# A change to a kernel

A Trainium2 kernel in Tile. Each change is traced through the code before it is run; then its result is given, and at the end why.

## The inputs

From the reference program:

~~~python
kernel_name = 'mk_adaln_attn_ffn_d1_seqx_r4_d3fd16'
~~~

The reference program's inputs, by name, type and shape:

~~~text
x: float32 [4, 512, 512]
fside_BxSxS_0: float32 [4, 512, 512]
cond_512: float32 [4, 128]
L0_cond_w: float32 [512]
L0_cond_u: float32 [512]
L0_attn_W_qkvz: float32 [12288, 512]
L0_attn_W_ba: float32 [64, 512]
L0_attn_conv_w: float32 [8192, 4]
L0_attn_dt_bias: float32 [32]
L0_attn_A_log: float32 [32]
L0_attn_norm_w: float32 [128]
L0_attn_W_out: float32 [512, 4096]
L0_cond2_w: float32 [512]
L0_cond2_u: float32 [512]
L0_ffn_weight: float32 [512, 512]
L0_ffn_bias: float32 [512]
~~~

## The kernel

This version passes the check below. Parts that the changes do not touch are left out, as marked.

~~~python
from contextlib import ExitStack
import concourse.bass as bass
import concourse.tile as tile
from concourse import mybir
from concourse.masks import make_identity
from concourse._compat import with_exitstack
F32 = mybir.dt.float32
I32 = mybir.dt.int32
AF = mybir.ActivationFunctionType
ALU = mybir.AluOpType
AX = mybir.AxisListType
PSUM = bass.MemoryType.PSUM
P = 128
# ... lines 14 to 20 stand in the diff
    shape[axis] = n
    return ap.to_broadcast(shape)
def backwards(ap):
    (ps, pn), (fs, fn) = ap.ap
    return bass.AP(ap.tensor, ap.offset + fs * (fn - 1), [[ps, pn], [-fs, fn]])
@with_exitstack
def kernel_body(
    ctx: ExitStack,
    tc: tile.TileContext,
    x: bass.AP,
    fside: bass.AP,
    cond: bass.AP,
# ... lines 33 to 46 left out
):
    nc = tc.nc
    B, S, D = x.shape
    HV = A_log.shape[0]
    HQ = HV // 2
    HD = norm_w.shape[0]
    KT = D // P
    NC = S // P
# ... lines 55 to 62 left out
    V, A, G, T, Q = (InOrder(e) for e in (nc.vector, nc.scalar, nc.gpsimd, nc.tensor, nc.sync))
    NB = P // BS
    NM = 2 * NC
    NU = B * HQ
    const = ctx.enter_context(tc.tile_pool(name="const", bufs=1))
    dram = ctx.enter_context(tc.tile_pool(name="dram", bufs=1, space=bass.MemoryType.DRAM))
    pp = ctx.enter_context(tc.tile_pool(name="pp", bufs=1, space=PSUM))
    banks = {"pp": 2, "pj": 3, "inv": 1, "st": 2}
    def bank(tag, name):
        return pp.tile([P, 512], F32, tag=tag, name=name, bufs=banks[tag])
    ident = const.tile([P, P], F32, name="ident")
# ... lines 74 to 90 left out
    for what, op in (("d", ALU.is_gt), ("t", ALU.is_ge)):
# ... lines 92 to 100 left out
    for i in range(2):
        t = const.tile([P, NM, P], F32, name=f"inv_t{i}")
        G.memset(t, 0.0)
        inv_t.append(t)
        t = const.tile([2 * BS, NM, 3 * BS], F32, name=f"inv_n{i}")
        G.memset(t, 0.0)
        inv_n.append(t)
    wu = const.tile([P, 4, KT], F32, name="wu")
    for n, v in enumerate((w1, w2, u1, u2)):
        Q.dma_start(out=wu[:, n, :], in_=v.rearrange("(n p) -> p n", p=P))
    alog = const.tile([P, HV], F32, name="alog")
    Q.dma_start(out=alog, in_=A_log.partition_broadcast(P))
    dtb = const.tile([P, HV], F32, name="dtb")
# ... lines 114 to 140 stand in the diff
    wosc = dram.tile([HQ, 2, P, D], F32, name="wosc")
    NG = (NU + GROUP - 1) // GROUP
    gsc = dram.tile([B, HQ, NC * 2 * P], F32, name="gsc")
    blocks_m = dram.tile([NG, GROUP, NB, NM, BS, BS], F32, name="blocks_m")
    blocks_n = dram.tile([NG, GROUP, NB, NM, BS, BS], F32, name="blocks_n")
    blocks_t = dram.tile([NG, GROUP, NB, NM, BS, BS], F32, name="blocks_t")
# ... lines 147 to 153 stand in the diff
        sp = main.enter_context(tc.tile_pool(name="sp", bufs=1))
        u1p = main.enter_context(tc.tile_pool(name="u1", bufs=1))
        u2p = main.enter_context(tc.tile_pool(name="u2", bufs=2))
        sm = main.enter_context(tc.tile_pool(name="sm", bufs=4))
        xT, cT, beta, gsum, eg = {}, {}, {}, {}, {}
# ... lines 159 to 176 stand in the diff
            d = slice(w["cb"] * P, (w["cb"] + 1) * P)
            Q.dma_start(out=raw, in_=src[w["b"], :, d].rearrange("(c p) d -> p c d", p=P))
            w["raw_" + what] = raw
        def turn_slice(w, what):
            ps = w["ps_" + what] = bank("pj", f"ps_{what}_{w['name']}")
            for c in range(NC):
                T.transpose(ps[:, c * P : (c + 1) * P], w["raw_" + what][:, c, :], ident)
        def wkv_start(n, b, cb, homes=None):
            w = {"n": n, "b": b, "cb": cb, "name": f"{n}_{b}_{cb}"}
            def tile_of(what):
                pool, tag = (homes or {}).get(what, (wkp, what))
                return pool.tile([P, S], F32, tag=tag, name=f"{what}_{w['name']}")
            w["tile"] = tile_of
            if n == 0 and cb == 0:
                xT[b] = bp.tile([P, KT, S], F32, tag="xT", name=f"xT_{b}")
                cT[b] = bp.tile([P, KT, S], F32, tag="cT", name=f"cT_{b}")
            return w
# ... lines 194 to 196 left out
        def wkv_bound(w):
            n, cb, k = w["n"], w["cb"], w["k"]
            w["ek"] = w["tile"]("ek")
            V.tensor_scalar_min(w["ek"], k, 30.0)
            w["d"] = w["tile"]("d")
            V.tensor_scalar(w["d"], k, wu[:, 2 + n, cb : cb + 1], 30.0, ALU.add, ALU.min)
        def wkv_exp(w):
            A.activation(w["ek"], w["ek"], AF.Exp)
            A.activation(w["d"], w["d"], AF.Exp)
        def wkv_x(w):
            if w["n"] == 0:
                b, cb = w["b"], w["cb"]
                A.activation(cT[b][:, cb], w["ps_x"], AF.Exp, scale=-1.0)
                A.copy(xT[b][:, cb], w["ps_x"])
        def wkv_mix(w):
            w["ekv"] = w["tile"]("ekv")
            G.tensor_tensor(w["ekv"], w["ek"], w["k"], ALU.mult)
            G.tensor_tensor(w["d"], w["d"], w["ek"], ALU.subtract)
        def wkv_scan(w, what, back):
            n, b, cb = w["n"], w["b"], w["cb"]
            dec = decay[:, n, cb, b : b + 1].to_broadcast([P, S])
            src = w["ek" if what == "d" else "ekv"]
# ... lines 219 to 227 left out
        def wkv_sum(w, what):
# ... lines 229 to 244 left out
            V.scalar_tensor_tensor(dst, num, scale[:, b : b + 1], w["df"], ALU.mult, ALU.mult)
            if n == 1:
                Q.dma_start(out=base2[b, cb], in_=num)
        def gates_product(g):
            b = g["b"]
            ps = bank("pj", f"ps_ba_{b}")
            ba = ps[:, : NC * 2 * HV].rearrange("p (c o) -> p c o", c=NC)
            for c in range(NC):
                for k in range(KT):
                    T.matmul(
                        ba[:, c, :], lhsT=cT[b][:, k, c * P : (c + 1) * P],
                        rhs=wbaT[:, k, :], start=(k == 0), stop=(k == KT - 1),
                    )
            g["ba"] = ps[:, : NC * 2 * HV].rearrange("p (c q f r) -> p c q f r", c=NC, f=2, r=2)
# ... lines 259 to 275 left out
        def gates_series(g):
# ... lines 277 to 292 left out
        def gates_sum(g):
            n = NC * HV
            ps = g["ps"] = bank("pj", f"ps_g_{g['b']}")
            flat = g["y"].rearrange("p c h -> p (c h)")
            for i, lhsT in enumerate((tri_le, tri_gt, ones)):
                T.matmul(ps[:, i * n : (i + 1) * n], lhsT=lhsT, rhs=flat, start=True, stop=True)
        def gates_keep(g):
            b, n, ps = g["b"], NC * HV, g["ps"]
            eg[b] = bp.tile([P, 3, NC, HV], F32, tag="eg", name=f"eg_{b}")
            A.activation(eg[b].rearrange("p a c h -> p (a c h)"), ps[:, : 3 * n], AF.Exp)
            gsum[b] = bp.tile([P, 2, NC, HV], F32, tag="gsum", name=f"gsum_{b}")
            sums = gsum[b].rearrange("p s c h -> p s (c h)")
            A.copy(sums[:, 0], ps[:, :n])
            V.tensor_scalar_mul(sums[:, 1], ps[:, :n], -1.0)
            g["flat"] = wkp.tile([P, S], F32, tag="ekv", name=f"sp_f_{b}")
            V.tensor_copy(
                g["flat"][:, :n].rearrange("p (q c r) -> p q c r", q=HQ, c=NC),
                gsum[b][:, 0].rearrange("p c (q r) -> p q c r", r=2),
            )
        def gates_turn(g):
            g["pt"] = bank("pj", f"ps_gt_{g['b']}")
            T.transpose(g["pt"][: NC * HV, :P], g["flat"][:, : NC * HV], ident)
        def gates_rows(g):
            b, n = g["b"], NC * HV
# ... lines 317 to 326 stand in the diff
            u[f"w{r}"] = w
            part = u[f"wpart{r}"] = w[:, :, P:] if r == 5 else w[:, :, :P]
            if b:
                Q.dma_start(out=part, in_=wsc[hq, r].rearrange("p (k o) -> p k o", k=KT))
                return
            raw = u[f"wraw{r}"] = ld.tile([P, D], F32, tag="raw", name=f"wraw_{n}_{r}")
            row = hq * SLAB + r * P
            Q.dma_start(out=raw, in_=W_qkvz[row : row + P, :])
        def slab_turn(n, r):
            b, hq, u = unit(n)
            if b == 0:
                ps = u[f"wps{r}"] = bank("pj", f"ps_w_{n}_{r}")
                for k in range(KT):
                    T.transpose(
                        ps[:, k * P : (k + 1) * P], u[f"wraw{r}"][:, k * P : (k + 1) * P], ident
                    )
        def slab_end(n, r):
            b, hq, u = unit(n)
            if b == 0:
                part = u[f"wpart{r}"]
                A.copy(part, u[f"wps{r}"].rearrange("p (k o) -> p k o", k=KT))
                if B > 1:
                    Q.dma_start(out=wsc[hq, r].rearrange("p (k o) -> p k o", k=KT), in_=part)
        def out_start(n, h):
# ... lines 351 to 355 left out
            raw = u[f"woraw{h}"] = ld.tile([P, KT, P], F32, tag="raw", name=f"woraw_{n}_{h}")
            f = (2 * hq + h) * HD
            Q.dma_start(out=raw, in_=W_out[:, f : f + HD].rearrange("(n p) f -> p n f", p=P))
        def out_turn(n, h):
# ... lines 360 to 364 left out
        def out_end(n, h):
# ... lines 366 to 370 left out
        def project(n, r, half):
            b, hq, u = unit(n)
            if half == 0:
                u[f"pp{r}"] = bank("pp", f"ps_p_{n}_{r}")
            for k in (2 * half, 2 * half + 1):
                T.matmul(
                    u[f"pp{r}"], lhsT=u[f"w{r}"][:, k, :], rhs=cT[b][:, k, :], start=(k == 0),
                    stop=(k == KT - 1),
                )
        def tap(n, r, back):
            b, hq, u = unit(n)
            blk = (hq, HQ + hq, 2 * HQ + 2 * hq, 2 * HQ + 2 * hq + 1)[r]
            ps = u[f"pp{r}"]
            if back == 0:
                u[f"y{r}"] = y = u2p.tile([P, S], F32, tag="y", name=f"y_{n}_{r}")
                A.activation(y, ps, AF.Copy, scale=cw[:, blk, 3:4])
                return
            y = u[f"y{r}"]
            V.scalar_tensor_tensor(
                y[:, back:], ps[:, : S - back], cw[:, blk, 3 - back : 4 - back], y[:, back:],
                ALU.mult, ALU.add,
            )
        def taps(n, r):
            for back in (1, 2, 3):
# ... lines 395 to 401 stand in the diff
            b, hq, u = unit(n)
            sq = u[f"sq{r}"] = u2p.tile([P, S], F32, tag="y", name=f"sq_{n}_{r}")
            A.activation(sq, u[f"x{r}"], AF.Square)
        def norms(n, r):
            b, hq, u = unit(n)
            ps = bank("pj", f"pss_{n}_{r}")
            u[f"pss{r}"] = ps[:, :NC]
            for c in range(NC):
                T.matmul(
                    ps[:, c : c + 1], lhsT=u[f"sq{r}"][:, c * P : (c + 1) * P],
                    rhs=ones[:, 0:1], start=True, stop=True,
                )
        def root_start(v, n, name):
            y = sm.tile([P, n], F32, tag=f"rs_y{n}", name=f"rs_y_{name}")
            t = sm.tile([P, n], F32, tag=f"rs_t{n}", name=f"rs_t_{name}")
            V.tensor_single_scalar(t.bitcast(I32), v.bitcast(I32), 1, ALU.logical_shift_right)
            V.tensor_scalar(
                y.bitcast(I32), t.bitcast(I32), -1.0, float(0x5F3759DF), ALU.mult, ALU.add
            )
            return v, y, t
        def root(v, y, t):
            for _ in range(3):
                G.tensor_tensor(t, y, y, ALU.mult)
                G.tensor_tensor(t, t, v, ALU.mult)
                G.tensor_scalar(t, t, -0.5, 1.5, ALU.mult, ALU.add)
                G.tensor_tensor(y, y, t, ALU.mult)
        def gap_load(n, what):
            b, hq, u = unit(n)
            pool, tag = {"d": (mp, "M"), "t": (u2p, "at")}[what]
            dk = u[what] = pool.tile([P, NM, P], F32, tag=tag, name=f"dk{what}_{n}")
            Q.dma_start(
                out=dk.rearrange("p m t -> p (m t)"), in_=gsc[b, hq].partition_broadcast(P)
            )
        def gap_mask(n, what):
            dk = units[n][what]
            G.tensor_tensor(dk, dk, bc(far[what], 1, NM), ALU.add)
        def gap_exp(n, what, part):
            b, hq, u = unit(n)
            dk = u[what]
            sign = 0 if what == "d" else 1
            for m in range(part * NM // 2, (part + 1) * NM // 2):
                A.activation(
                    dk[:, m, :], dk[:, m, :], AF.Exp, scale=2.0 * sign - 1.0,
                    bias=gsum[b][:, sign, m // 2, 2 * hq + m % 2 : 2 * hq + m % 2 + 1],
                )
        def key_norm(n):
            b, hq, u = unit(n)
# ... lines 449 to 470 stand in the diff
        def key_matrix(n, part):
            b, hq, u = unit(n)
            M = u["d"]
            for c in (2 * part, 2 * part + 1):
                for h in range(2):
                    m = 2 * c + h
                    V.scalar_tensor_tensor(
                        M[:, m, :], u["kk"][:, c, :], u["nbr"][:, c, h : h + 1], M[:, m, :],
                        ALU.mult, ALU.mult,
                    )
        def key_blocks(n):
            M = units[n]["d"]
            g, i = divmod(n, GROUP)
            for d in range(NB):
                at = slice(d * BS, (d + 1) * BS)
                Q.dma_start(
                    out=blocks_m[g, i, d].rearrange("m i j -> i m j"), in_=M[at, :, at]
                )
        ROWS = "u d m i j -> (u d m) (i j)"
        group = {}
        def group_size(g):
            return min(GROUP, NU - g * GROUP) * NB * NM
        def group_load(g):
            size = group_size(g)
            L = group[g] = sp.tile([P, BS, BS], F32, tag="L", name=f"L_{g}")
# ... lines 496 to 512 stand in the diff
            A.copy(Lt[:size], L[:size].rearrange("p i j -> p j i"))
            for there, t in ((blocks_n, L), (blocks_t, Lt)):
                Q.dma_start(
                    out=there[g].rearrange(ROWS)[:size],
                    in_=t[:size].rearrange("p i j -> p (i j)"),
                )
        b0, b1, b2, b3 = (slice(d * BS, (d + 1) * BS) for d in range(NB))
        lo, hi = slice(0, 2 * BS), slice(2 * BS, 4 * BS)
        def inverse_load(n):
            b, hq, u = unit(n)
            Tt, Tn = u["Tt"], u["Tn"] = inv_t[n % 2], inv_n[n % 2]
            g, i = divmod(n, GROUP)
# ... lines 525 to 533 left out
        def by_matrix(name):
            return bank("inv", name).rearrange("p (m t) -> p m t", m=NM)
        def inverse_1(n):
            b, hq, u = unit(n)
            M, Tt = u["d"], u["Tt"]
            ps = u["i"] = by_matrix(f"ps_i_{n}")
            for to, up, dn in ((b0, b0, b1), (b1, b2, b3)):
                for m in range(NM):
                    T.matmul(
                        ps[to, m, :BS], lhsT=M[dn, m, up], rhs=Tt[dn, m, dn], start=True, stop=True
# ... lines 544 to 550 stand in the diff
            Tn, nv = u["Tn"], u["nv"]
            ps = u["i"] = by_matrix(f"ps_j_{n}")
            for to, at, col in ((b0, b0, b0), (b2, b1, b2)):
                for m in range(NM):
                    T.matmul(
                        ps[to, m, :BS], lhsT=Tn[at, m, col], rhs=nv[at, m, :], start=True, stop=True
                    )
            for m in range(NM):
                T.matmul(
                    ps[b1, m, :BS], lhsT=nv[b0, m, :], rhs=Tn[b0, m, b0], start=True, stop=True
                )
        def inverse_2_end(n):
# ... lines 563 to 567 left out
        def inverse_3(n):
# ... lines 569 to 575 left out
        def inverse_3_end(n):
# ... lines 577 to 589 left out
        def turn(n, r):
# ... lines 591 to 595 left out
        def turn_end(n, r):
            b, hq, u = unit(n)
            ps = u[f"turn{r}"]
            if r == 1:
                kt = u["kt"] = u1p.tile([P, NC, P], F32, tag="kt", name=f"kt_{n}")
                A.copy(kt.rearrange("p c d -> p (c d)"), ps)
                return
            if r == 2:
                u["vb"] = u2p.tile([P, NC, 2, HD], F32, tag="vb", name=f"vb_{n}")
            for c in range(NC):
                A.activation(
                    u["vb"][:, c, r - 2, :], ps[:, c * P : (c + 1) * P], AF.Copy,
                    scale=u["br"][:, c, r - 2 : r - 1],
# ... lines 609 to 615 stand in the diff
        def queries_end(n, part):
            b, hq, u = unit(n)
            two = u["t"][:, 4 * part : 4 * part + 4].rearrange("p (c h) t -> p c h t", c=2)
            V.tensor_tensor(two, bc(u["kq"][:, 2 * part : 2 * part + 2], 2, 2), two, ALU.mult)
        def query_norm(n):
            b, hq, u = unit(n)
            u["qe"] = sm.tile([P, NC], F32, tag="qe", name=f"qe_{n}")
            V.tensor_scalar(
                u["qe"], u["pss0"], HD * EPS, float(HD) * HD * EPS * EPS, ALU.mult, ALU.add
            )
        def z_product(n, j, half):
# ... lines 627 to 636 left out
        def z_silu(n, j):
            b, hq, u = unit(n)
            if j == 0:
                u["nz"] = u1p.tile([P, NC, 2, HD], F32, tag="nz", name=f"nz_{n}")
# ... lines 641 to 643 left out
        def factor(n, what, c, h):
            b, hq, _ = unit(n)
            return eg[b][:, what, c, 2 * hq + h : 2 * hq + h + 1]
        def chunk_r(n, c):
# ... lines 648 to 660 left out
        def chunk_q_end(n, c):
# ... lines 662 to 667 left out
        def chunk_w(n, c):
# ... lines 669 to 676 left out
        def chunk_w_end(n, c):
# ... lines 678 to 686 left out
        def chunk_t(n, c):
# ... lines 688 to 699 left out
        def chunk_t_end(n, c):
# ... lines 701 to 704 left out
            if c < NC - 1:
                new = u2p.tile([P, 2, HD], F32, tag="state", name=f"state_{n}_{c}")
                if c:
                    for h in range(2):
                        V.scalar_tensor_tensor(
                            new[:, h, :], u["state"][:, h, :], factor(n, 2, c, h),
                            u["pst"][:, h, :], ALU.mult, ALU.add,
                        )
                else:
                    V.tensor_copy(new, u["pst"][:, 0:2, :])
                u["state"] = new
            if c:
                V.tensor_tensor(u["o"][:, c], u["po"][:, 0:2, :], u["qs"], ALU.add)
            else:
                V.tensor_copy(u["o"][:, c], u["po"][:, 0:2, :])
# ... lines 720 to 726 stand in the diff
        def out_norm(n):
            b, hq, u = unit(n)
            V.scalar_tensor_tensor(u["ms"], u["ms"], 1.0 / HD, bc(u["qe"], 2, 2), ALU.mult, ALU.add)
            u["oroot"] = root_start(u["ms"].rearrange("p c h -> p (c h)"), 2 * NC, f"o_{n}")
        def out_root(n):
            root(*units[n]["oroot"])
        def out_scale(n, h):
# ... lines 734 to 745 left out
        def head_end(n, h):
            b, hq, u = unit(n)
            if h == 0:
                u["hT"] = u1p.tile([P, 2, S], F32, tag="hT", name=f"hT_{n}")
            A.copy(u["hT"][:, h, :], u["ps_h"])
        def out_product(n, db):
            b, hq, u = unit(n)
            ps = u[f"out{db}"] = bank("pj", f"ps_out_{n}_{db}")
            for h in range(2):
                T.matmul(
                    ps, lhsT=u[f"wo{h}"][:, db * P : (db + 1) * P], rhs=u["hT"][:, h, :],
                    start=(h == 0), stop=(h == 1),
                )
        def out_add(n, db):
            b, hq, u = unit(n)
            V.tensor_tensor(xT[b][:, db], xT[b][:, db], u[f"out{db}"], ALU.add)
            if db == KT - 1:
                if hq == HQ - 1:
                    Q.dma_start(out=x1[b], in_=xT.pop(b))
                del units[n]
# ... lines 766 to 898 stand in the diff
                inverse_load(1)
                for f, *rest in later:
                    f(rest[0], *rest[1:])
    with tc.tile_pool(name="fin", bufs=1) as fin, tc.tile_pool(name="fin2", bufs=2) as fin2:
        bias = fin.tile([1, D], F32, name="bias")
        nc.sync.dma_start(out=bias, in_=ffn_b.unsqueeze(0))
        bwT = fin.tile([P, KT, D], F32, name="bwT")
        for n in range(KT):
            w = fin2.tile([P, D], F32, tag="fw", name=f"fw_{n}")
            nc.sync.dma_start(out=w, in_=ffn_w[n * P : (n + 1) * P, :])
            ab = fin2.tile([P, D], F32, tag="fa", name=f"fa_{n}")
# ... lines 910 to 923 left out
            cb_ = fin2.tile([P, KT, S], F32, tag="cb", name=f"cb_{b}")
# ... lines 925 to 956 left out
    arrays, args = {}, []
# ... lines 958 to 961 left out
    for i, (shape, dtype) in enumerate(_OUTS):
# ... lines 963 to 969 left out
~~~

## The check

Each version is built for the chip and then run in the instruction-level simulator with its race detector on. The run must end, and the outputs must be finite and agree with the reference within bounds. A version can fail by a data race, a semaphore race, a deadlock, NaN or inf, wrong values, a read of memory that it has not written, or a refusal by the build. The simulator fills memory that was never written with NaN and refuses most reads of bytes that still belong to an earlier tile. Tile gives a tile its slot at its first write; tiles of one tag take their slots in the order in which the code first writes them, while other ready work may be reordered; a deadlock over slots is found when the kernel is built.

## Change 1, to the kernel above

~~~diff
--- before.py
+++ after.py
@@ -14,7 +14,7 @@
 EPS = 1e-6
 BS = 32
 GROUP = 4
-AHEAD = 5
+AHEAD = 6
 def bc(ap, axis, n):
     ap = ap.unsqueeze(axis)
     shape = list(ap.shape)
@@ -114,27 +114,6 @@
     Q.dma_start(out=dtb, in_=dt_bias.partition_broadcast(P))
     nw = const.tile([P, 1], F32, name="nw")
     Q.dma_start(out=nw, in_=norm_w.rearrange("(p o) -> p o", o=1))
-    tf = const.tile([P, B], F32, name="tf")
-    with tc.tile_pool(name="tcond", bufs=1) as tp:
-        tcond = tp.tile([P, B, cond.shape[1]], F32, name="tcond")
-        Q.dma_start(out=tcond, in_=cond.partition_broadcast(P))
-        V.tensor_reduce(tf, tcond, AX.X, ALU.add)
-    A.activation(tf, tf, AF.Exp, scale=-1.0)
-    V.tensor_scalar_add(tf, tf, 1.0)
-    V.reciprocal(tf, tf)
-    half_tf = const.tile([P, B], F32, name="half_tf")
-    V.tensor_scalar(half_tf, tf, 0.5, 0.5, ALU.mult, ALU.add)
-    scale = const.tile([P, B], F32, name="scale")
-    V.tensor_scalar(scale, tf, 0.2, 0.8, ALU.mult, ALU.add)
-    ew = const.tile([P, 2, KT], F32, name="ew")
-    A.activation(ew, wu[:, 0:2, :], AF.Exp)
-    A.activation(ew, ew, AF.Exp, scale=-1.0)
-    decay = const.tile([P, 2, KT, B], F32, name="decay")
-    for n in range(2):
-        V.tensor_tensor(decay[:, n], bc(ew[:, n, :], 2, B), bc(half_tf, 1, KT), ALU.mult)
-    nea = const.tile([P, HV], F32, name="nea")
-    A.activation(nea, alog, AF.Exp)
-    V.tensor_scalar_mul(nea, nea, -1.0)
     base2 = dram.tile([B, KT, P, S], F32, name="base2")
     x1 = dram.tile([B, P, KT, S], F32, name="x1")
     wsc = dram.tile([HQ, SLAB // P, P, KT * P], F32, name="wsc")
@@ -147,7 +126,7 @@
     with ExitStack() as main:
         bp = main.enter_context(tc.tile_pool(name="bp", bufs=2))
         wkp = main.enter_context(tc.tile_pool(name="wk", bufs=1))
-        ld = main.enter_context(tc.tile_pool(name="ld", bufs=3))
+        ld = main.enter_context(tc.tile_pool(name="ld", bufs=4))
         wp = main.enter_context(tc.tile_pool(name="wp", bufs=1))
         kp = main.enter_context(tc.tile_pool(name="kp", bufs=AHEAD + 2))
         mp = main.enter_context(tc.tile_pool(name="mp", bufs=AHEAD + 1))
@@ -159,18 +138,40 @@
         units = {}
         def unit(n):
             return (*divmod(n, HQ), units.setdefault(n, {}))
-        wba_raw = ld.tile([2 * HV, D], F32, tag="raw", name="wba_raw")
-        Q.dma_start(out=wba_raw, in_=W_ba)
-        wbaT = wp.tile([P, KT, 2 * HV], F32, name="wbaT")
-        ps = bank("pj", "ps_wba")
-        for k in range(KT):
-            T.transpose(
-                ps[:, k * 2 * HV : (k + 1) * 2 * HV], wba_raw[:, k * P : (k + 1) * P],
-                ident[: 2 * HV, : 2 * HV],
-            )
-        A.copy(wbaT.rearrange("p k o -> p (k o)"), ps[:, : KT * 2 * HV])
-        cw = wp.tile([P, 4 * HQ, 4], F32, name="cw")
-        Q.dma_start(out=cw, in_=conv_w.rearrange("(n p) k -> p n k", p=P))
+        first_raw = {}
+        for cb in range(KT):
+            for what, src in (("k", fside), ("x", x)):
+                if what == "k":
+                    raw = ld.tile([P, NC, P], F32, tag="raw", name=f"raw_k_first_{cb}")
+                else:
+                    pool, tag = (u2p, "y") if cb < 2 else (u1p, "kt" if cb == 2 else "v")
+                    raw = pool.tile([P, NC, P], F32, tag=tag, name=f"raw_x_first_{cb}")
+                A.dma_start(
+                    out=raw,
+                    in_=src[0, :, cb * P : (cb + 1) * P].rearrange("(c p) d -> p c d", p=P),
+                )
+                first_raw[what, cb] = raw
+        tf = const.tile([P, B], F32, name="tf")
+        with tc.tile_pool(name="tcond", bufs=1) as tp:
+            tcond = tp.tile([P, B, cond.shape[1]], F32, name="tcond")
+            Q.dma_start(out=tcond, in_=cond.partition_broadcast(P))
+            V.tensor_reduce(tf, tcond, AX.X, ALU.add)
+        A.activation(tf, tf, AF.Exp, scale=-1.0)
+        V.tensor_scalar_add(tf, tf, 1.0)
+        V.reciprocal(tf, tf)
+        half_tf = const.tile([P, B], F32, name="half_tf")
+        V.tensor_scalar(half_tf, tf, 0.5, 0.5, ALU.mult, ALU.add)
+        scale = const.tile([P, B], F32, name="scale")
+        V.tensor_scalar(scale, tf, 0.2, 0.8, ALU.mult, ALU.add)
+        ew = const.tile([P, 2, KT], F32, name="ew")
+        A.activation(ew, wu[:, 0:2, :], AF.Exp)
+        A.activation(ew, ew, AF.Exp, scale=-1.0)
+        decay = const.tile([P, 2, KT, B], F32, name="decay")
+        for n in range(2):
+            V.tensor_tensor(decay[:, n], bc(ew[:, n, :], 2, B), bc(half_tf, 1, KT), ALU.mult)
+        nea = const.tile([P, HV], F32, name="nea")
+        A.activation(nea, alog, AF.Exp)
+        V.tensor_scalar_mul(nea, nea, -1.0)
         def load_slice(w, what):
             raw = ld.tile([P, NC, P], F32, tag="raw", name=f"raw_{what}_{w['name']}")
             src = {"k": fside, "x": x}[what]
@@ -317,10 +318,12 @@
             rows = wkp.tile([P, S], F32, tag="d", name=f"sp_r_{b}")
             A.copy(rows[:n, :P], g["pt"][:n, :P])
             Q.dma_start(out=gsc[b].rearrange("q (x t) -> (q x) t", t=P), in_=rows[:n, :P])
-        def slab_start(n, r):
-            b, hq, u = unit(n)
-            tag, bufs = {0: ("wx", 3), 1: ("wk", 2), 2: ("wx", 3), 3: ("wx", 3)}.get(r, ("wz", 1))
-            if r == 5:
+        def slab_start(n, r, home=None):
+            b, hq, u = unit(n)
+            tag, bufs = {0: ("wx", 3), 1: ("wk", 1), 2: ("wx", 3), 3: ("wx", 3)}.get(r, ("wz", 1))
+            if home is not None:
+                w = home.rearrange("p (k o) -> p k o", k=KT)
+            elif r == 5:
                 w = u["w4"]
             else:
                 w = wp.tile([P, KT, (2 if r == 4 else 1) * P], F32, tag=tag, bufs=bufs, name=f"w_{n}_{r}")
@@ -395,7 +398,7 @@
                 tap(n, r, back)
         def silu(n, r):
             b, hq, u = unit(n)
-            pool, tag = {0: (u2p, "q"), 1: (kp, "k"), 2: (u2p, "v"), 3: (u2p, "v")}[r]
+            pool, tag = {0: (u2p, "q"), 1: (kp, "k"), 2: (u1p, "v"), 3: (u1p, "v")}[r]
             u[f"x{r}"] = pool.tile([P, S], F32, tag=tag, name=f"{tag}_{n}_{r}")
             A.activation(u[f"x{r}"], u[f"y{r}"], AF.Silu)
         def square(n, r):
@@ -449,22 +452,24 @@
             kn = sm.tile([P, NC], F32, tag="kn", name=f"kn_{n}")
             V.tensor_scalar_add(kn, u["pss1"], HD * EPS)
             u["kroot"] = root_start(kn, NC, f"k_{n}")
+            u["rk"] = u["kroot"][1]
         def key_root(n):
+            root(*units[n]["kroot"])
+            key_factors(n)
+        def key_factors(n):
             b, hq, u = unit(n)
             hs = slice(2 * hq, 2 * hq + 2)
-            root(*u["kroot"])
-            rk = u["kroot"][1]
+            rk = u["rk"]
             br = u["br"] = kp.tile([P, NC, 2], F32, tag="br", name=f"br_{n}")
             G.tensor_tensor(br, beta[b][:, :, hs], bc(rk, 2, 2), ALU.mult)
-            nrk = u["kroot"][2]
-            G.tensor_scalar(nrk, rk, -1.0, None, ALU.mult)
-            nbr = u["nbr"] = sm.tile([P, NC, 2], F32, tag="nbr", name=f"nbr_{n}")
-            G.tensor_tensor(nbr, br, bc(nrk, 2, 2), ALU.mult)
+            nbr = u["nbr"] = kp.tile([P, NC, 2], F32, tag="nbr", name=f"nbr_{n}")
+            G.tensor_tensor(nbr, br, bc(rk, 2, 2), ALU.mult)
+            G.tensor_scalar(nbr, nbr, -1.0, None, ALU.mult)
             nbe = u["nbe"] = kp.tile([P, NC, 2], F32, tag="nbe", name=f"nbe_{n}")
             G.tensor_tensor(nbe, nbr, eg[b][:, 0, :, hs], ALU.mult)
         def key_pairs(n):
             b, hq, u = unit(n)
-            ps = u["kk"] = bank("pj", f"ps_kk_{n}").rearrange("p (c t) -> p c t", t=P)
+            ps = u["kk"] = bank("inv", f"ps_kk_{n}").rearrange("p (c t) -> p c t", t=P)
             for c in range(NC):
                 k = u["x1"][:, c * P : (c + 1) * P]
                 T.matmul(ps[:, c], lhsT=k, rhs=k, start=True, stop=True)
@@ -496,17 +501,17 @@
             Q.dma_start(
                 out=L[:size].rearrange("p i j -> p (i j)"), in_=blocks_m[g].rearrange(ROWS)[:size]
             )
-        def group_step(g, j):
+        def group_step(g, j, E=G):
             size, L = group_size(g), group[g]
             left = BS - 1 - j
             t = sp.tile([P, BS * BS // 4], F32, tag="t", name=f"t_{g}_{j}")
             t = t[:, : left * j].rearrange("p (i j) -> p i j", j=j)
-            G.tensor_tensor(
+            E.tensor_tensor(
                 t[:size], bc(L[:size, j + 1 :, j], 2, j), bc(L[:size, j, :j], 1, left), ALU.mult
             )
-            G.tensor_tensor(L[:size, j + 1 :, :j], L[:size, j + 1 :, :j], t[:size], ALU.add)
+            E.tensor_tensor(L[:size, j + 1 :, :j], L[:size, j + 1 :, :j], t[:size], ALU.add)
             if j == BS - 2:
-                G.memset(L.rearrange("p i j -> p (i j)")[:size, :: BS + 1], 1.0)
+                E.memset(L.rearrange("p i j -> p (i j)")[:size, :: BS + 1], 1.0)
         def group_end(g):
             size, L = group_size(g), group.pop(g)
             Lt = sp.tile([P, BS, BS], F32, tag="Lt", name=f"Lt_{g}")
@@ -544,7 +549,7 @@
                     )
         def inverse_1_end(n):
             b, hq, u = unit(n)
-            u["nv"] = u2p.tile([2 * BS, NM, BS], F32, tag="nv", name=f"nv_{n}")
+            u["nv"] = u1p.tile([2 * BS, NM, BS], F32, tag="nv", name=f"nv_{n}")
             V.tensor_copy(u["nv"], u["i"][lo, :, :BS])
         def inverse_2(n):
             b, hq, u = unit(n)
@@ -609,7 +614,7 @@
                 )
         def queries(n):
             b, hq, u = unit(n)
-            ps = u["kq"] = bank("pj", f"ps_kq_{n}").rearrange("p (c t) -> p c t", t=P)
+            ps = u["kq"] = bank("inv", f"ps_kq_{n}").rearrange("p (c t) -> p c t", t=P)
             for c in range(NC):
                 tok = slice(c * P, (c + 1) * P)
                 T.matmul(ps[:, c], lhsT=u["x1"][:, tok], rhs=u["x0"][:, tok], start=True, stop=True)
@@ -720,7 +725,7 @@
         def chunk_squares(n, c):
             b, hq, u = unit(n)
             for h in range(2):
-                junk = u2p.tile([P, HD], F32, tag="junk", name=f"junk_{n}_{c}_{h}")
+                junk = u1p.tile([P, HD], F32, tag="junk", name=f"junk_{n}_{c}_{h}")
                 A.activation(
                     junk, u["o"][:, c, h, :], AF.Square, accum_out=u["ms"][:, c, h : h + 1]
                 )
@@ -766,133 +771,249 @@
         K, F, C, O, W = AHEAD, 0, -1, -2, -3
         plan = [
             [(chunk_w, C, 0), (out_product, W, 0), (z_silu, O, 1), (chunk_w_end, C, 0),
-             (queries_end, C, 1), (gap_mask, K, "d"), (out_norm, O), (out_root, O), ("load",),
-             ("wkv", load_slice, "k")],
+             (queries_end, C, 1), (gap_mask, K, "d"), (out_norm, O), (out_root, O), ("load",)],
             [(out_product, W, 1), ("gate", gates_product), (gap_exp, K, "d", 0), (out_add, W, 0),
              (gap_mask, F, "t"), (slab_start, F, 2)],
             [(chunk_t, C, 0), (inverse_1, F), ("wkv", turn_slice, "k"), (out_add, W, 1),
-             (chunk_t_end, C, 0), ("gate", gates_exp), (gap_exp, K, "d", 1), ("sub", 1, 2)],
+             (chunk_t_end, C, 0), ("gate", gates_exp), (gap_exp, K, "d", 1), ("sub", 1, 21)],
             [(slab_turn, K, 1), (out_product, W, 2), (out_product, W, 3), ("wkv", wkv_copy),
              (inverse_1_end, F), (out_scale, O, 0), (gap_exp, F, "t", 0), (chunk_squares, C, 0),
-             ("gate", gates_series), ("sub", 3, 4), ("wkv", load_slice, "x")],
-            [(chunk_r, C, 1), (inverse_2, F), ("gate", gates_sum), (out_add, W, 2),
+             ("gate", gates_series), ("wkv", load_slice, "x"), ("sub", 2, 22)],
+            [(chunk_r, C, 1), (inverse_2, F), (out_add, W, 2),
              (chunk_r_end, C, 1), (out_add, W, 3), (slab_end, K, 1), (chunk_q_end, C, 1),
-             (gap_exp, F, "t", 1), ("sub", 5, 6)],
+             (gap_exp, F, "t", 1), ("sub", 3, 23)],
             [(project, K, 1, 0), (head_turn, O, 0), (slab_turn, F, 2), ("wkv", turn_slice, "x"),
-             ("gate", gates_keep), (inverse_2_end, F), (out_scale, O, 1), ("wkv", wkv_bound),
-             ("sub", 7, 8)],
-            [(chunk_w, C, 1), (project, K, 1, 1), ("gate", gates_turn), (chunk_w_end, C, 1),
-             (head_end, O, 0), (slab_end, F, 2), ("wkv", wkv_exp), ("wkv", wkv_x), ("sub", 9, 10),
-             (slab_start, F, 3)],
+             (inverse_2_end, F), (out_scale, O, 1), ("wkv", wkv_bound), ("sub", 4, 24)],
+            [(chunk_w, C, 1), (project, K, 1, 1), ("gate", gates_sum), (chunk_w_end, C, 1),
+             (head_end, O, 0), (slab_end, F, 2), ("wkv", wkv_exp), ("wkv", wkv_x),
+             (slab_start, F, 3), ("sub", 5, 25)],
             [(project, F, 2, 0), (head_turn, O, 1), (tap, K, 1, 0), (taps, K, 1),
-             ("gate", gates_rows), ("wkv", wkv_mix), ("sub", 11, 12)],
-            [(chunk_t, C, 1), (inverse_3, F), (chunk_t_end, C, 1), (head_end, O, 1), (silu, K, 1),
-             ("wkv", wkv_scan, "d", False), ("sub", 13, 14), (slab_start, F, 0)],
-            [(project, F, 2, 1), (slab_turn, F, 3), (inverse_3_end, F), ("wkv", wkv_scan, "d", True),
-             (square, K, 1), (chunk_squares, C, 1), ("sub", 15, 16)],
+             ("gate", gates_keep), ("wkv", wkv_mix), ("sub", 6, 26)],
+            [(chunk_t, C, 1), (inverse_3, F), ("gate", gates_turn), (chunk_t_end, C, 1), (head_end, O, 1), (silu, K, 1),
+             ("wkv", wkv_scan, "d", False), (slab_start, F, 0), ("sub", 7, 27)],
+            [(project, F, 2, 1), (slab_turn, F, 3), ("gate", gates_rows), (inverse_3_end, F), ("wkv", wkv_scan, "d", True),
+             (square, K, 1), (chunk_squares, C, 1), ("sub", 8, 28)],
             [(chunk_r, C, 2), (inverse_4, F), (tap, F, 2, 0), (slab_end, F, 3), (tap, F, 2, 1),
              (chunk_r_end, C, 2), (tap, F, 2, 2), (tap, F, 2, 3), (chunk_q_end, C, 2),
-             ("wkv", wkv_sum, "d"), ("sub", 17, 18), (slab_start, C, 4), (slab_start, C, 5)],
+             ("wkv", wkv_sum, "d"), (slab_start, C, 4), (slab_start, C, 5), ("sub", 9, 29)],
             [(project, F, 3, 0), (norms, K, 1), (slab_turn, F, 0), (inverse_4_end, F), (silu, F, 2),
-             ("wkv", wkv_scan, "n", False), ("sub", 19, 20)],
+             ("wkv", wkv_scan, "n", False), ("sub", 10, 30)],
             [(chunk_w, C, 2), (project, F, 3, 1), (chunk_w_end, C, 2), (key_norm, K), (key_root, K),
-             (slab_end, F, 0), ("wkv", wkv_scan, "n", True), ("sub", 21, 22)],
-            [(project, F, 0, 0), (turn, F, 2), (tap, F, 3, 0), (taps, F, 3), ("wkv", wkv_sum, "n"),
-             ("sub", 23, 24), (out_start, O, 0)],
+             (slab_end, F, 0), ("wkv", wkv_scan, "n", True), ("sub", 11, None)],
+            [(project, F, 0, 0), (turn, F, 2), (tap, F, 3, 0), (taps, F, 3), ("store",), ("wkv", wkv_sum, "n"), (out_start, O, 0), ("sub", 12, None)],
             [(chunk_t, C, 2), (slab_turn, C, 4), (chunk_t_end, C, 2), (silu, F, 3),
-             (turn_end, F, 2), ("wkv", wkv_under), ("sub", 25, 26)],
+             (turn_end, F, 2), ("soon", load_slice, "k"), ("wkv", wkv_under), ("sub", 13, None)],
             [(project, F, 0, 1), (turn, F, 1), (slab_turn, C, 5), (slab_end, C, 4),
-             (chunk_squares, C, 2), ("wkv", wkv_over), ("sub", 27, 28), (out_start, O, 1)],
+             (chunk_squares, C, 2), ("wkv", wkv_over), (out_start, O, 1), ("sub", 14, None)],
             [(chunk_r, C, 3), (key_pairs, K), (tap, F, 0, 0), (slab_end, C, 5), (turn_end, F, 1),
              (tap, F, 0, 1), (chunk_r_end, C, 3), (tap, F, 0, 2), (tap, F, 0, 3),
-             (chunk_q_end, C, 3), ("sub", 29, 30)],
-            [(z_product, C, 0, 0), (turn, F, 3), (key_matrix, K, 0), (silu, F, 0)],
+             (chunk_q_end, C, 3), ("sub", 15, None)],
+            [(z_product, C, 0, 0), (turn, F, 3), (key_matrix, K, 0), (silu, F, 0), ("sub", 16, None)],
             [(chunk_w, C, 3), (z_product, C, 0, 1), (out_turn, O, 0), (chunk_w_end, C, 3),
-             (turn_end, F, 3), (square, F, 0), (key_matrix, K, 1), ("wkv", wkv_end), ("store",),
-             (gap_load, K + 1, "d"), (slab_start, K + 1, 1)],
-            [(z_product, C, 1, 0), (out_turn, O, 1), (out_end, O, 0), (key_blocks, K)],
+             (turn_end, F, 3), (square, F, 0), (key_matrix, K, 1), ("wkv", wkv_end),
+             (gap_load, K + 1, "d"), (slab_start, K + 1, 1), ("sub", 17, None)],
+            [(z_product, C, 1, 0), (out_turn, O, 1), (out_end, O, 0), (key_blocks, K), ("sub", 18, None)],
             [(chunk_t, C, 3), (norms, F, 0), (queries, F), (z_silu, C, 0), (out_end, O, 1),
-             (inverse_load, F + 1)],
+             (inverse_load, F + 1), ("sub", 19, None)],
             [(z_product, C, 1, 1), (chunk_t_end, C, 3), (query_norm, F), (queries_end, F, 0),
-             (chunk_squares, C, 3), (gap_load, F + 1, "t")],
+             (chunk_squares, C, 3), (gap_load, F + 1, "t"), ("sub", 20, None)],
         ]
         INVERSE = (
             inverse_1, inverse_1_end, inverse_2, inverse_2_end, inverse_3, inverse_3_end,
             inverse_4, inverse_4_end,
         )
         EXTRA = {
-            2: (0, 0), 4: (0, 1), 5: (0, 2), 6: (0, 3), 9: (1, 0), 10: (1, 1), 12: (1, 2), 13: (1, 3),
+            3: (0, 0), 4: (0, 1), 5: (0, 2), 7: (0, 3), 9: (1, 0), 11: (1, 1), 12: (1, 2), 13: (1, 3),
         }
         GATES = 8
-        spread = {
-            "k": (u2p, "q"), "ekv": (u2p, "q"), "ek": (u2p, "v"), "d": (u2p, "v"), "f": (u2p, "y"),
-            "b": (u1p, "kt"),
-        }
-        stages = [s[1:] for line in plan for s in line if s[0] == "wkv"]
+        lent = []
+        for pool, tag, count, shape in (
+            (mp, "M", AHEAD + 1, [P, NM, P]), (u2p, "at", 2, [P, NM, P]),
+            (u2p, "o", 2, [P, NC, 2, HD]), (u2p, "vb", 2, [P, NC, 2, HD]),
+        ):
+            for i in range(count):
+                t = pool.tile(shape, F32, tag=tag, name=f"lent_{tag}_{i}")
+                flat = t.rearrange("p m t -> p (m t)" if len(shape) == 3 else "p c h d -> p (c h d)")
+                lent += [flat[:, :S], flat[:, S : 2 * S]]
+        for tag in ("f", "b"):
+            lent.append(wkp.tile([P, S], F32, tag=tag, name=f"lent_{tag}"))
+        lent.reverse()
+        homes = []
+        for pool, tag, shape in ((u1p, "nz", [P, NC, 2, HD]), (u1p, "hT", [P, 2, S])):
+            t = pool.tile(shape, F32, tag=tag, name=f"lent_{tag}")
+            flat = t.rearrange("p a s -> p (a s)" if len(shape) == 3 else "p c h d -> p (c h d)")
+            homes += [flat[:, :S], flat[:, S : 2 * S]]
+        for i in range(2):
+            homes.append(u2p.tile([P, S], F32, tag="q", name=f"lent_q_{i}"))
+        def first_turn(w):
+            for what, tag in (("k", "pj"), ("x", "pp")):
+                ps = w["ps_" + what] = bank(tag, f"ps_{what}_first_{w['cb']}")
+                for c in range(NC):
+                    T.transpose(
+                        ps[:, c * P : (c + 1) * P], first_raw[what, w["cb"]][:, c, :], ident
+                    )
+        def first_bound(w):
+            cb, ps = w["cb"], w["ps_k"]
+            for what in ("k", "ek", "d", "ekv", "df", "db", "nb"):
+                w[what] = lent.pop()
+            w["nf"] = w["ek"]
+            V.tensor_scalar_min(w["ek"], ps, 30.0)
+            V.tensor_scalar(w["d"], ps, wu[:, 2, cb : cb + 1], 30.0, ALU.add, ALU.min)
+            A.copy(w["k"], ps)
+        def first_scan(w, what):
+            dec = decay[:, 0, w["cb"], 0:1].to_broadcast([P, S])
+            src = w["ek" if what == "d" else "ekv"]
+            V.tensor_tensor_scan(w[what + "f"], dec, src, 0.0, ALU.mult, ALU.add)
+            V.tensor_tensor_scan(
+                backwards(w[what + "b"]), dec, backwards(src), 0.0, ALU.mult, ALU.add
+            )
+        def first_mix(w):
+            G.tensor_tensor(w["ekv"], w["ek"], w["k"], ALU.mult)
+            G.tensor_tensor(w["d"], w["d"], w["ek"], ALU.subtract)
+            G.tensor_tensor(w["k"], w["d"], w["k"], ALU.mult)
+        def first_sum(w, what):
+            ps = w["sum_" + what] = bank("st", f"ps_{what}_first_{w['cb']}")
+            parts = (w["d" if what == "d" else "k"], w[what + "f"], w[what + "b"])
+            for i, part in enumerate(parts):
+                T.matmul(ps, lhsT=ident, rhs=part, start=(i == 0), stop=(i == 2))
+        def first_end(w):
+            cb, den = w["cb"], w["df"]
+            V.tensor_scalar_max(den, w["sum_d"], 1e-8)
+            e = cT[0][:, cb]
+            V.scalar_tensor_tensor(den, e, 1.0, den, ALU.add, ALU.mult)
+            V.reciprocal(den, den)
+            V.scalar_tensor_tensor(e, w["sum_n"], scale[:, 0:1], den, ALU.mult, ALU.mult)
         work = []
+        stages = (
+            first_turn, first_bound, wkv_exp, wkv_x, first_mix, (first_scan, "d"), (first_sum, "d"),
+            (first_scan, "n"), (first_sum, "n"), first_end,
+        )
         for cb in range(KT):
-            w = wkv_start(0, 0, cb, spread if cb % 2 else None)
-            for i, (f, *args) in enumerate(stages):
-                work.append((i + cb * len(stages) // 2, cb, f, w, args))
-        for _, _, f, w, args in sorted(work, key=lambda s: s[:2]):
+            w = wkv_start(0, 0, cb)
+            for i, f in enumerate(stages):
+                work.append((i + 4 * cb, cb, f, w))
+        turned = 0
+        for i, (_, cb, f, w) in enumerate(sorted(work, key=lambda s: s[:2])):
+            f, *args = f if isinstance(f, tuple) else (f,)
             f(w, *args)
+            if i % 6 == 5 and turned < AHEAD:
+                if turned == 0:
+                    for n in range(AHEAD):
+                        if n < 2:
+                            slab_start(n, 1, homes[n])
+                if turned + 2 < AHEAD:
+                    slab_start(turned + 2, 1, homes[turned + 2])
+                slab_turn(turned, 1)
+                slab_end(turned, 1)
+                turned += 1
+        for n in range(turned, AHEAD):
+            slab_turn(n, 1)
+            slab_end(n, 1)
+        wba_raw = ld.tile([2 * HV, D], F32, tag="raw", name="wba_raw")
+        Q.dma_start(out=wba_raw, in_=W_ba)
+        wbaT = wp.tile([P, KT, 2 * HV], F32, name="wbaT")
+        ps = bank("pj", "ps_wba")
+        for k in range(KT):
+            T.transpose(
+                ps[:, k * 2 * HV : (k + 1) * 2 * HV], wba_raw[:, k * P : (k + 1) * P],
+                ident[: 2 * HV, : 2 * HV],
+            )
+        A.copy(wbaT.rearrange("p k o -> p (k o)"), ps[:, : KT * 2 * HV])
+        cw = wp.tile([P, 4 * HQ, 4], F32, name="cw")
+        Q.dma_start(out=cw, in_=conv_w.rearrange("(n p) k -> p n k", p=P))
         g = {"b": 0}
-        for line in plan:
-            for s in line:
-                if s[0] == "gate":
-                    s[1](g)
-        early = [
-            (f, *args) for shift in (K + 1, K) for line in plan for f, *rest in line
-            if not isinstance(f, str) and rest[0] == shift for args in (rest[1:],)
-        ]
-        work = [
-            (i + 5 * n, n, f, args) for n in range(AHEAD) for i, (f, *args) in enumerate(early)
-        ]
-        for _, n, f, args in sorted(work, key=lambda s: s[:2]):
-            f(n, *args)
-        for f, *args in early:
-            if f in (gap_load, slab_start, gap_mask):
-                f(AHEAD, *args)
+        def first_key(n):
+            project(n, 1, 0)
+            project(n, 1, 1)
+        def first_conv(n):
+            tap(n, 1, 0)
+            taps(n, 1)
+        kn = kp.tile([P, AHEAD * NC], F32, tag="kn", bufs=1, name="kn_first")
+        def first_norm(n):
+            silu(n, 1)
+            square(n, 1)
+            norms(n, 1)
+            V.tensor_scalar_add(kn[:, n * NC : (n + 1) * NC], units[n]["pss1"], HD * EPS)
+        gates_product(g)
+        first_key(0)
+        gates_exp(g)
+        first_key(1)
+        first_conv(0)
+        gates_series(g)
+        gates_sum(g)
+        first_key(2)
+        first_conv(1)
+        gates_keep(g)
+        gates_turn(g)
+        gates_rows(g)
+        for n in range(AHEAD + 1):
+            gap_load(n, "d")
         gap_load(0, "t")
-        gap_mask(0, "t")
-        group_load(0)
-        for j in range(1, BS - 1):
-            group_step(0, j)
+        slab_start(AHEAD, 1)
+        first_norm(0)
+        for n in range(2, AHEAD):
+            first_conv(n)
+            if n + 1 < AHEAD:
+                first_key(n + 1)
+            first_norm(n - 1)
+        first_norm(AHEAD - 1)
+        many = root_start(kn, AHEAD * NC, "first")
+        root(*many)
+        for n in range(AHEAD):
+            units[n]["rk"] = many[1][:, n * NC : (n + 1) * NC]
+            key_factors(n)
+            gap_mask(n, "d")
+            gap_exp(n, "d", 0)
+            gap_exp(n, "d", 1)
+            key_pairs(n)
+            key_matrix(n, 0)
+            key_matrix(n, 1)
+            key_blocks(n)
+            if n == GROUP - 1:
+                group_load(0)
+        extras = {}
+        def extra(i):
+            b, hq = divmod(i, HQ)
+            if i not in extras and hq in EXTRA and i < NU:
+                n, cb = EXTRA[hq]
+                if b + (n == 0) < B:
+                    extras[i] = wkv_start(n, b + (n == 0), cb)
+            return extras.get(i)
         for i in range(NU - W):
             b, hq = divmod(i, HQ)
-            w = g = None
-            if hq in EXTRA and i < NU:
-                n, cb = EXTRA[hq]
-                if b + (n == 0) < B:
-                    w = wkv_start(n, b + (n == 0), cb)
-            if hq == GATES and b + 1 < B:
-                g = {"b": b + 1}
-            s = i + 1 if i else -1
-            s = s // GROUP if s > 0 and s % GROUP == 0 and s < NU else None
+            w, soon = extra(i), extra(i + 1)
+            g = {"b": b + 1} if hq == GATES and b + 1 < B else None
+            s, half = (i + 2) // GROUP, (i + 2) % GROUP
+            s = s if s and half < 2 and s * GROUP < NU else None
             later = []
-            for line in plan:
+            for slot, line in enumerate(plan):
                 for f, *rest in line:
                     if f == "wkv":
                         if w:
                             rest[0](w, *rest[1:])
+                    elif f == "soon":
+                        if soon:
+                            rest[0](soon, *rest[1:])
                     elif f == "gate":
                         if g:
                             rest[0](g)
                     elif f == "load":
-                        if s is not None:
+                        if s is not None and half == 0:
                             group_load(s)
                     elif f == "sub":
-                        if s is not None:
-                            for j in rest:
-                                group_step(s, j)
+                        if s is not None and rest[half] is not None:
+                            group_step(s, rest[half])
                     elif f == "store":
-                        if s is not None:
+                        if s is not None and half == 1:
                             group_end(s)
                     elif 0 <= i + rest[0] < NU:
                         if i == 0 and (f in INVERSE or f == gap_load and rest[0] > K):
                             later.append((f, *rest))
-                        elif i or f not in (gap_mask, inverse_load):
+                        elif i or f != inverse_load:
                             f(i + rest[0], *rest[1:])
+                if i == 0 and slot == 16:
+                    for j in range(1, BS - 1):
+                        group_step(0, j, V)
             if i == 0:
                 group_end(0)
                 inverse_load(0)
~~~

### Trace

1. Hunks in order.
- AHEAD 5 to 6: `kp` 8 bufs, `mp` 7 bufs.
- The `tf`..`nea` constants move behind the opening of the main pools.
- `ld` 3 to 4 bufs.
- `first_raw`: four "raw" tiles for k, and x tiles in "y", "y", "kt", "v", loaded on the scalar queue. `wba`/`cw` move later.
- `slab_start` gains `home`; tag "wk" 2 to 1.
- `silu` 2 and 3 move to `u1p` "v".
- `key_root` is split into `root` and `key_factors`; `nbr` moves to `kp`.
- `key_pairs` and `queries` move from bank tag "pj" (3) to "inv" (1).
- `group_step` gains an engine argument E; "nv" and "junk" move to `u1p`.
- Plan, prologue and main loop are rewritten: lent tiles, batch norm, two-trip group steps, `soon`.

2. Constants: `wu` and `alog` are written by DMA before `ew` and `nea`. `decay` and `scale` are first read in `first_scan` and `first_end`, after their writes. Nothing is read early.

3. Lent tiles, by count. With S = 512 (one bank per `[P, 512]` tile), NC = 4, NM = 8, so an M tile holds 1024 floats, two halves of S. 7+2+2+2 = 13 tiles give 26 halves; "f" and "b" make 28. `first_bound` pops 7 for each of 4 `cb`: 28. `nf` reuses `ek`, whose last reader besides the scans is `first_mix`, earlier in code; the forward n scan overwrites `ek` after the d scans. `homes`: 2+2+2 = 6 = AHEAD. Counts match.

4. Could the "raw" ring lock in the prologue? Sorted work has 40 items; slab turns fall after i = 5, 11, 17, 23, 29, 35. Items with keys 0-3 take i 0-3, keys 4-7 take 4-11, keys 8-9 take 12-17, keys 10-11 take 18-21, key 12 takes 22-24. So `first_turn` of cb 3 is i = 24, after `slab_turn(3, 1)`. A strict ring would make `wraw_3` wait for `raw_k_first_3`. Slots come from a free pool, though: after `slab_turn(0)` the slot of `wraw_0` is free for `wraw_2`, and cb 2's turn (i = 14) or `slab_turn(1)` frees one for `wraw_3`. No cycle is established here.

5. "wk" with one buffer: `slab_start(6, 1)` before the loop, `project(K, 1, ...)` at plan lines 5 and 6, next `slab_start(K + 1, 1)` at line 18. Closed. "v" in `u1p`: `turn(F, 2)` at line 13 reads x2, `silu(F, 3)` at line 14 writes x3, `turn(F, 3)` at line 17 precedes the next trip's `silu(F, 2)`. Closed.

6. Batch norm: `kn` has 24 columns, filled by six `first_norm` calls before `root_start(kn, AHEAD * NC, "first")`; `rk` slices match the columns. "y" ring: y_0, y_1 live, then `silu(0)` frees y_0 for sq_0; y_2 follows sq_0's `norms`. Two slots suffice.

7. Group schedule: group 1 holds units 4-7; at i = 1 line 19 `key_blocks(7)` runs. At i = 2, half 0, `group_load(1)` and steps 1..20; at i = 3, half 1, steps 21..30 by line 11, `("store",)` at line 13, `inverse_load(4)` at line 20. Group 0: V runs steps 1..30 at slot 16 of i = 0, on `L_0` loaded after `key_blocks(3)`; `group_end(0)` follows the plan. Elementwise and memset on the vector engine into SBUF are legal.

8. M ring: units 0-6 fill 7 slots. `gap_load(7, "d")` at i = 0 goes into `later`, after the inverse functions that last read unit 0's M. Closed.

9. Bank tag "inv", `bufs` 1, in a middle trip. `inverse_1`..`inverse_4_end` occupy lines 2-11; `key_pairs(K)` is line 16 with `key_matrix` at 17 and 18; `queries(F)` is line 20, `queries_end(F, 0)` line 21, and `queries_end(C, 1)` line 0 of the next trip, ahead of `inverse_1` at line 2. Each tile is read out before the next is written.

10. The first trip differs. Does the delayed inverse still find "inv" empty? At i = 0, `if i == 0 and (f in INVERSE or ...)` puts `inverse_1`..`inverse_4_end` into `later`. `queries` is not in that set, so line 20 writes `ps_kq_0` in "inv" and line 21 reads only `u["kq"][:, 0:2]`. The other half, `u["kq"][:, 2:4]`, is read by `(queries_end, C, 1)`, requiring i - 1 >= 0: i = 1, line 0.

11. Before that, still at i = 0, `for f, *rest in later` runs `inverse_1(0)`, whose `by_matrix` asks `bank("inv", ...)`. Its first matmul needs the only slot, held by `ps_kq_0` until V's `queries_end(0, 1)`. On V that instruction is issued after `V.tensor_copy(u["nv"], u["i"][lo, :, :BS])` of `inverse_1_end(0)`, which reads the result of `inverse_1(0)`. Hence matmul -> release of `ps_kq_0` -> `queries_end(0, 1)` -> V's `inverse_1_end(0)` -> matmul: a cycle.

12. Could the scheduler hoist `queries_end(0, 1)`? Its data (`kq`, the "t" tile after `gap_exp`) are ready, so free reordering would break the cycle. V is made by `InOrder(e)`; its body is left out, but its name and its use per engine say that code order is kept on V. The former "pj" tag had three slots separate from `by_matrix`, so the tile could stay live across the delayed inverse. `key_pairs` is safe even at i = 0, since both `key_matrix` parts precede `later`.

13. Weighing: prologue counts, rings and group schedule hold. The one-slot "inv" tag with `ps_kq_0` live across the delayed `inverse_1(0)` is a slot cycle under in-order issue, found while building, before any value is computed. The remaining doubt is the unseen body of `InOrder`. The forecast is a deadlock.

Verdict before the run: it deadlocks (chance of passing: 10 in 100).

### Result

The version deadlocked.

~~~text
DeadlockException: Deadlock detected!
Tile ps_i_0_1137 (needed by I-1138, InstMatmult from kernel.py::62) is waiting for a slot of tag 'inv' of pool 'pp' (bufs=1); all of that tag's slots are held by ps_kq_0_1109.
Tile dkd_7_1205 (needed by I-1206, InstDMACopy from kernel.py::62) is waiting for a slot of tag 'M' of pool 'mp' (bufs=7); all of that tag's slots are held by dkd_0_500, dkd_1_502, dkd_2_504, dkd_3_506, dkd_4_508, dkd_5_510, dkd_6_512.
If the tiles on a line above must be live at the same time, raise bufs= for their tag or give some of them another tag.
  line 1086, in kernel: with _tile.TileContext(nc) as tc:
~~~

## Trying a fix

Step 11 of the trace found this fault: `ps_i_0_1137` waits for tag 'inv' (bufs=1), held by `ps_kq_0_1109` until `queries_end(0, 1)`. `dkd_7_1205` only follows: `dkd_0_500` is released after the blocked inverse. The repair must put `queries(0)` behind the delayed inverse.

~~~diff
--- before.py
+++ after.py
@@ -1008,5 +1008,8 @@
                             group_end(s)
                     elif 0 <= i + rest[0] < NU:
-                        if i == 0 and (f in INVERSE or f == gap_load and rest[0] > K):
+                        if i == 0 and (
+                            f in INVERSE or f in (queries, queries_end)
+                            or f == gap_load and rest[0] > K
+                        ):
                             later.append((f, *rest))
                         elif i or f != inverse_load:
~~~

`later` keeps plan order, so `queries(0)` and `queries_end(0, 0)` follow `inverse_4_end(0)`, and `queries_end(0, 1)` opens trip 1 ahead of `inverse_1(1)`. That is the order of every other trip, and no tile or slot is added. `ps_kk_6` is read out before `later` starts. The risk is a fault in later trips, which the build had not reached, or a race or wrong value in the rewritten prologue, which has not yet been simulated. Chance of passing: 80 in 100.

The patched version passed the check.

The run confirms the first trip's new order and that step 4's "raw" ring builds; it tests no hunk alone, and the patched version was not run on a chip. The patch cures the fault, giving up only the place of `queries(0)` before the delayed inverse. One correction: "The repair must put `queries(0)` behind the delayed inverse" is too strong, since issuing `queries_end(0, 1)` before `later` would also free the slot.

## Why change 1 failed

The rule, from the one slot of tag "inv" and the code order kept on V: a tile's last reader has to be issued before any instruction on its own in-order engine that waits for the next tile's writer. Before the change `queries` took its bank from "pj", whose three slots were separate from `by_matrix`, so its tile could stay live across the delayed inverse.

On a chip. The build stops while the instructions are being ordered, so no program exists and nothing reaches a chip.

The trace in hindsight. The forecast was right. Steps 10 and 11 decided it and hold. The recounts agree: 28 lent pops, 6 homes, 24 `kn` columns, `first_turn` of cb 3 at i = 24, group steps 1..20 and then 21..30. Step 12 rested on the left-out body of `InOrder`; the message fits its reading that code order holds on V. Step 8 rightly put `gap_load(7, "d")` after the inverse functions, and its wait went away with the "inv" cycle. The pass of the patched version settles, for this check, the doubts about the "raw" ring in step 4 and the other rings and counts.

To carry over. When a PSUM tile is moved to a one-slot tag shared with other work, trace the special first trip as well as a middle one: on the in-order engine of each tile's last reader, that reader must be issued before anything that waits for the next tile's writer, directly or through other engines, and before that writer itself where it runs on the same engine. A writer on another engine may stand earlier in the code and wait, as long as that reader needs nothing issued behind the writer on the writer's in-order engine.
